# A change to a kernel

A Trainium2 kernel in raw Bass. Each change is traced through the code before it is run; then its result is given, and at the end why.

## The inputs

From the reference program:

~~~python
kernel_name = 'mk_perceiver_d2_seqx_r4_082b63'
~~~

The reference program's inputs, by name, type and shape:

~~~text
x: float32 [8, 64, 512]
ctx_2048: float32 [8, 1601, 512]
itok_BxS_0_1023: int32 [8, 64]
L0_xattn_W_kvc: float32 [512, 128]
L0_xattn_W_dq: float32 [512, 192]
L0_xattn_W_uq: float32 [192, 2048]
L0_xattn_W_qr: float32 [192, 1024]
L0_xattn_W_uk: float32 [128, 2048]
L0_xattn_W_kr: float32 [128, 64]
L0_xattn_W_uv: float32 [128, 2048]
L0_xattn_W_o: float32 [2048, 512]
L0_attn_Wq: float32 [512, 2048]
L0_attn_Wk: float32 [512, 2048]
L0_attn_Wv: float32 [512, 2048]
L0_attn_Wo: float32 [2048, 512]
L0_attn_lambda_init: float32 [16]
L0_ffn_w_gate_up: float32 [4096, 512]
L0_ffn_w_proj: float32 [512, 2048]
L1_xattn_decay: float32 []
L1_xattn_W_in: float32 [512, 512]
L1_xattn_b_in: float32 [512]
L1_xattn_W_out: float32 [512, 512]
L1_xattn_b_out: float32 [512]
L1_xattn_gamma: float32 [512]
L1_xattn_beta: float32 [512]
L1_attn_w_q: float32 [512, 512]
L1_attn_w_k: float32 [128, 512]
L1_attn_w_v: float32 [128, 512]
L1_attn_w_o: float32 [512, 512]
L1_attn_q_gain: float32 [16]
L1_ffn_SU_ug: float32 [512]
L1_ffn_SU_dp: float32 [2048]
L1_ffn_Wscale_ug: float32 [4096]
L1_ffn_Wscale_dp: float32 [512]
L1_ffn_W_up: float32 [2048, 512]
L1_ffn_W_gate: float32 [2048, 512]
L1_ffn_W_down: float32 [512, 2048]
~~~

## The kernel

This version passes the check below. Parts that the changes do not touch are left out, as marked.

~~~python
from contextlib import ExitStack
import numpy as np
import concourse.bass as bass
from concourse import mybir
F32 = mybir.dt.float32
F32R = mybir.dt.float32r
BF16 = mybir.dt.bfloat16
F16 = mybir.dt.float16
I32 = mybir.dt.int32
ALU = mybir.AluOpType
ACT = mybir.ActivationFunctionType
AX = mybir.AxisListType
P = 128
B, S, D = 8, 64, 512
N = B * S
M = N // P
C = D // P
T = 1601
LN_EPS = 1e-5
NEG = -1e30
WIN = 9
LAT, QC, ROPE = 128, 192, 64
H, HD = 16, 128
PAIRS = H // 2
# ... lines 25 to 30 left out
class Chain:
    def __init__(self, eng, sem):
        self.eng, self.sem, self.n, self.base = eng, sem, 0, 0
# ... lines 34 to 37 left out
    def wait(self, back=0):
        self.eng.wait_ge(self.sem, self.base + (self.n - back))
    def loop(self, start, end, body):
        with self.eng.Fori(start, end) as i:
            n0, per = self.n, self.per
            self.base = i * per
            self.n = n0 - start * per
            body(i)
            assert self.n - (n0 - start * per) == per, (self.n - n0 + start * per, per)
        self.base, self.n = 0, n0 + (end - start) * per
# ... lines 48 to 71 left out
class Core:
    def __init__(self, nc, ctx, dram):
        self.nc, self.ctx, self.dram = nc, ctx, dram
        self.recycle_scope, self.recycled = None, None
# ... lines 76 to 80 left out
        self.raw = [self.sb(f"w_raw{k}", [P, 1024], F32) for k in range(4)]
# ... lines 82 to 86 left out
        self.bank = ctx.enter_context(nc.psum_tensor("banks", [P, 8, 512], F32))
# ... lines 88 to 100 left out
    def sb(self, name, shape, dt):
        return self.ctx.enter_context(self.nc.sbuf_tensor(name, shape, dt))
    def sem(self, name, keep=False):
        if self.recycled is None or keep:
            return self.ctx.enter_context(self.nc.semaphore(name))
        sem = self.recycle_scope.enter_context(self.nc.semaphore(name))
        self.recycled.append(sem.num)
        return sem
# ... lines 109 to 111 left out
        for dst, src in pieces:
# ... lines 113 to 116 left out
    def split_low(self, pool, k, n, cols=1024):
        pool.wait_ge(self.split_hi[k], n)
        self.nc.gpsimd.tensor_tensor(self.wl[k][:, 0:cols], self.raw[k][:, 0:cols],
                                     self.wh[k][:, 0:cols].bitcast(F32), ALU.subtract).then_inc(self.split_lo[k], 1)
class Normed:
    def __init__(self, core, scope, name, transposed=True, dt=F32R):
        sb = lambda n, shape, dt: scope.enter_context(core.nc.sbuf_tensor(f"{name}_{n}", shape, dt))
        self.xn = sb("xn", [P, M, D], F32)
        if transposed:
            self.xTh, self.xTl = sb("xT_high", [P, C, N], dt), sb("xT_low", [P, C, N], dt)
            self.high = self.xTh[:, :, :].bitcast(F32) if dt == F32R else self.xTh[:, :, :]
class LayerNorm:
    def __init__(self, core, to, transposed=True, x=None):
        self.to, self.x = to, core.x if x is None else x
        self.c, self.u, self.transposed = core, core.lns, transposed
        core.lns += 1
        self.t = core.lnts
        if transposed:
            core.lnts = self.t + 1
# ... lines 136 to 158 left out
    def scalar(self, act):
        c, nc, u = self.c, self.c.nc, self.u
        act.wait_ge(c.ln_var, u + 1)
        nc.scalar.activation(c.std[:, 1, :], c.std[:, 0, :], ACT.Sqrt).then_inc(c.ln_std, 1)
        if self.transposed:
            for m in range(M):
                act.wait_ge(c.ln_tr, M * self.t + m + 1)
                nc.scalar.copy(self.to.xTh[:, :, m * P:(m + 1) * P],
                               c.bank[:, m % 2, :].rearrange("p (c t) -> p c t", c=C)).then_inc(c.ln_hi, 1)
    def tensor(self, pe):
        c, nc, u = self.c, self.c.nc, self.u
        for m in range(M):
            pe.wait_ge(c.ln_xn, M * u + m + 1)
            if m >= 2:
                pe.wait_ge(c.ln_lo, M * self.t + m - 1)
            for k in range(C):
                ins = nc.tensor.transpose(c.bank[:, m % 2, k * P:(k + 1) * P], self.to.xn[:, m, k * P:(k + 1) * P],
                                          c.ident[:, :])
            ins.then_inc(c.ln_tr, 1)
class ContextSums:
    R, HALF = 12, 6
    BUFS = 4
    def __init__(self, core, scope):
        self.c = core
        nc = core.nc
        sb = lambda name, shape, dt=F32: scope.enter_context(nc.sbuf_tensor("cs_" + name, shape, dt))
# ... lines 185 to 187 left out
        self.rows = [sb(f"rows{n}", [P, self.HALF, D]) for n in range(self.BUFS)]
# ... lines 189 to 201 left out
        sem = lambda name: core.sem("cs_" + name)
# ... lines 203 to 206 left out
        self.wt_done, self.wt_out, self.turned, self.mean_ready = sem("wt_done"), sem("wt_out"), sem("turned"), sem("mean_ready")
        self.s_done, self.s_out, self.memsets = sem("s_done"), sem("s_out"), sem("memsets")
    def sync(self, sp):
# ... lines 210 to 216 left out
        for b in range(B):
            for h in range(2):
# ... lines 219 to 221 left out
                src = d["ctx_2048"][b * T:b * T + P * self.R, :].rearrange("(p r) k -> p r k", p=P)
# ... lines 223 to 226 left out
    def gpsimd(self, pool):
        nc = self.c.nc
        nc.gpsimd.memset(self.ones[:, :], 1.0).then_inc(self.memsets, 1)
        nc.gpsimd.memset(self.col[:, :, 1], 1.0 / T).then_inc(self.memsets, 1)
    def scalar(self, act):
        c, nc = self.c, self.c.nc
        act.wait_ge(self.in_, 16 * 5)
        nc.scalar.activation(self.dec[:, 1:2], self.dec[:, 0:1], ACT.Exp, scale=-1.0).then_inc(self.dec_e, 1)
        for n in range(2):
            for k in range(C):
                act.wait_ge(self.wt_done, C * n + k + 1)
                nc.scalar.copy(self.wT[n][:, k, :], c.bank[:, 2 + k % 2, :]).then_inc(self.wt_out, 1)
    def vector(self, dve, ch):
# ... lines 240 to 260 left out
        turned = c.bank[:, 4, 0:C * B * 2].rearrange("p (c b n) -> p n c b", c=C, n=2)
# ... lines 262 to 316 left out
class SummaryAttention:
    def __init__(self, core, scope, cs):
        self.c, self.cs = core, cs
        self.to = Normed(core, scope, "sa", transposed=False)
        self.z = Normed(core, scope, "sa_z", transposed=False)
        self.ln = LayerNorm(core, self.to, transposed=False)
        self.ln2 = LayerNorm(core, self.z, transposed=False, x=self.to.xn)
        self.gb = scope.enter_context(core.nc.sbuf_tensor("sa_gamma_beta", [P, 2, D], F32))
        self.in_, self.y_done, self.y_ok = core.sem("sa_in"), core.sem("sa_y_done"), core.sem("sa_out")
# ... lines 326 to 329 left out
    def scalar(self, act):
        self.ln.scalar(act)
        self.ln2.scalar(act)
    def tensor(self, pe):
        c, nc = self.c, self.c.nc
        pe.wait_ge(self.cs.s_out, 3)
        for m in range(M):
            nc.tensor.matmul(c.bank[:, m, :], c.onehot[:, m * P:(m + 1) * P], self.cs.summary[:, :], start=True, stop=True).then_inc(self.y_done, 1)
# ... lines 338 to 357 left out
class WindowAttention:
    G, TG = N // 8, 8
    R4 = 4
    KEYS = WIN * 8
    def __init__(self, core, scope, ctxsum):
        self.c, self.cs = core, ctxsum
        nc = core.nc
        sb = lambda scope: (lambda name, shape, dt: scope.enter_context(nc.sbuf_tensor("wa_" + name, shape, dt)))
# ... lines 366 to 414 left out
        sem = lambda name: core.sem("wa_" + name)
# ... lines 416 to 431 left out
        self.y_done, self.y_add, self.inv_ok, self.cs_in, self.kst_out, self.qr_add = (
            sem("y_done"), sem("y_add"), sem("inv_ok"), sem("cs_in"), sem("kst_out"), sem("qr_add"))
# ... lines 434 to 436 left out
    def sync(self, sp):
# ... lines 438 to 449 left out
        def load(i):
            for k, name, w in ((0, "L0_xattn_W_uq", 2 * HD), (1, "L0_xattn_W_qr", 2 * ROPE)):
                src = d[name][:, bass.ds(i * w, w)]
                c.fill(sp, k, f[k] + (k == 0) + 1 + i, [(c.raw[k][:, 0:w], src[0:P, :]), (c.raw[k][:, w:2 * w], src[QC - P:QC, :])])
            c.fill(sp, 2, f[2] + 2 + i, [(c.raw[2][:, 0:2 * HD], d["L0_xattn_W_uk"][:, bass.ds(i * 2 * HD, 2 * HD)])])
# ... lines 455 to 515 left out
    def scalar(self, act):
# ... lines 517 to 569 left out
        R = self.G // 4
# ... lines 571 to 612 left out
    def ids(self, dve, ch):
# ... lines 614 to 653 left out
        wide = lambda a: a.unsqueeze(2).broadcast_to([P, self.G, WIN])
# ... lines 655 to 662 left out
    def vector(self, dve, ch):
# ... lines 664 to 683 left out
        def queries(i, first):
# ... lines 685 to 696 left out
            for q in range(4):
                src, dst = slice(q * 32, q * 32 + 32), slice((q ^ 1) * 32, (q ^ 1) * 32 + 32)
# ... lines 699 to 704 left out
        R = self.G // 4
# ... lines 706 to 748 left out
    def tensor(self, pe):
# ... lines 750 to 837 left out
        R = self.G // 4
        pe.wait_ge(self.qa_out, 2 * PAIRS)
        pe.wait_ge(self.qr_sum, 2 * PAIRS)
# ... lines 841 to 872 left out
        def outputs(i, first, last=False):
            pe.wait_ge(c.split_lo[0], f[0] + 2 + PAIRS + i)
# ... lines 875 to 884 left out
            for m in range(M):
                for h in range(2):
                    v = tuple(t[h][:, m * P:(m + 1) * P] for t in self.vo)
                    ins = mm3(nc, c.bank[:, 4 + m, :], v, tuple(t[:, h * D:(h + 1) * D] for t in (c.wh[3], c.wl[3])),
                              first and h == 0, last and h == 1)
                if last or m == M - 1:
                    ins.then_inc(self.y_done, 1)
        outputs(0, True)
        with pe.Fori(1, PAIRS - 1) as i:
# ... lines 894 to 901 stand in the diff
        self.ln = LayerNorm(core, self.to)
        self.q = sb("da_q", [P, 2, N], F32)
# ... lines 904 to 910 stand in the diff
        self.at = [sb(f"da_at{h}", [P, M, P], F32) for h in range(2)]
        self.oh = [sb(f"da_oh{h}", [P, N], F32R) for h in range(2)]
        self.ol = [sb(f"da_ol{h}", [P, N], F32R) for h in range(2)]
        self.mask = sb("da_mask", [P, S], F32)
        self.lam = sb("da_lam", [P, 3, H], F32)
        sem = lambda name: core.sem("da_" + name)
# ... lines 917 to 921 left out
        self.y_done, self.y_add, self.zero, self.lam_e = sem("y_done"), sem("y_add"), sem("zero"), sem("lam_e")
# ... lines 923 to 928 stand in the diff
        sp.dma_start(self.lam[:, 0, :], d["L0_attn_lambda_init"].unsqueeze(0).broadcast_to([P, H])).then_inc(self.in_, 16)
        ws = [d[n].rearrange("(c p) n -> p c n", p=P) for n in ("L0_attn_Wq", "L0_attn_Wk", "L0_attn_Wv")]
        wo = d["L0_attn_Wo"].rearrange("(h p) n -> p h n", p=P)
        def load(i):
            for k in range(4):
                if k < 3:
                    src = ws[k][:, :, bass.ds(i * 2 * HD, 2 * HD)]
                    dst = c.raw[k][:, :].rearrange("p (c n) -> p c n", c=C)
                    c.fill(sp, k, self.f[k] + 1 + i, [(dst, src)])
# ... lines 938 to 969 stand in the diff
                    act.wait_ge(self.o_done, 2 * i)
# ... lines 971 to 994 stand in the diff
        dve.wait_ge(self.lam_e, 1)
        ch(v.tensor_scalar(self.lam[:, 2, :], self.lam[:, 1, :], 1.0, None, ALU.add))
# ... lines 997 to 1002 left out
        def add_out(i):
# ... lines 1004 to 1010 stand in the diff
                    dve.wait_ge(self.s_done, 2 * i)
                v.tensor_copy(self.k[:, h, :], c.bank[:, h, :]).then_inc(self.k_out, 1)
            for h in range(2):
# ... lines 1014 to 1016 left out
                for p in range(2):
                    rows, keys = slice(p * S, (p + 1) * S), slice(p * S, (p + 1) * S)
                    ch(v.scalar_tensor_tensor(s[rows, :, :], sc[rows, :, keys], A_SCALE,
                                              self.mask[rows, :].unsqueeze(1).broadcast_to([S, 8, S]), ALU.mult, ALU.add))
# ... lines 1021 to 1023 left out
                v.tensor_tensor(s[:, :, :], s[:, :, :], mx[:, :].unsqueeze(2).broadcast_to([P, 8, S]), ALU.subtract).then_inc(self.s_sub, 1)
            if not first:
                add_out(i - 1)
            for h in range(2):
                e, r = self.e[h], self.r[h]
                dve.wait_ge(self.e_done, 2 * i + h + 1)
                ch(v.tensor_reduce(r[:, 0, :], e[:, :, :], AX.X, ALU.add))
# ... lines 1031 to 1033 left out
                ch(v.tensor_scalar(r[:, 1, M:2 * M], r[:, 1, M:2 * M], self.lam[:, 2, bass.ds(i * 2 + h, 1)], None, ALU.mult))
                ch.wait()
                ch(v.tensor_tensor(e[:, :, :], e[:, :, :], r[:, 1, :].unsqueeze(2).broadcast_to([P, 8, S]), ALU.mult))
                ch.wait()
                if not first:
                    dve.wait_ge(self.at_done, 2 * i)
# ... lines 1040 to 1051 stand in the diff
        w = lambda k: (c.wh[k][:, :].rearrange("p (c n) -> p c n", c=C), c.wl[k][:, :].rearrange("p (c n) -> p c n", c=C))
        def project(i):
# ... lines 1054 to 1056 left out
            for m in range(M):
                out = c.bank[:, (0, 1, 6, 7)[m], :]
                if m < 2:
                    self.bank_free(pe, m)
                for h in range(2):
# ... lines 1062 to 1068 stand in the diff
                for h in range(2):
                    if k == 1:
# ... lines 1071 to 1076 stand in the diff
                        ins = mm3(nc, c.bank[:, h, :], (wh[:, j, cols], wl[:, j, cols]), (self.to.xTh[:, j, :], self.to.xTl[:, j, :]), j == 0, j == C - 1)
                    ins.then_inc(self.proj, 1)
            for h in range(2):
# ... lines 1080 to 1083 left out
                for half in range(2):
                    for m in range(M):
                        rows, cols = slice(half * 64, half * 64 + 64), slice(m * P, (m + 1) * P)
                        ins = nc.tensor.matmul(c.bank[:, 2 + 2 * h + half, cols], self.q[rows, h, cols], self.k[rows, h, cols],
# ... lines 1088 to 1102 left out
            for h in range(2):
                pe.wait_ge(self.a_done, 4 * i + 2 * h + 2)
                if not first:
                    pe.wait_ge(self.y_add, M * i)
# ... lines 1107 to 1112 stand in the diff
                for m in range(M):
# ... lines 1114 to 1123 stand in the diff
BF16_EPS32 = float(np.finfo(np.float32).eps)
class TernaryWeights:
    STEPS = 2 * F0 // 512 + C
    GR = 2048 // GROUP
    def __init__(self, core, keep, scope):
        self.c = core
        nc = core.nc
# ... lines 1131 to 1224 stand in the diff
        self.c, self.w = core, weights
        nc = core.nc
        sb = lambda name, shape, dt=F32: scope.enter_context(nc.sbuf_tensor("ff_" + name, shape, dt))
        self.to = Normed(core, scope, "ff", dt=F16)
        self.ln = LayerNorm(core, self.to)
        self.h = sb("h", [P, FT, N])
# ... lines 1231 to 1243 left out
    def gpsimd(self, pool):
        nc = self.c.nc
# ... lines 1246 to 1257 stand in the diff
            pool.wait_ge(self.hh_ok, f + 1)
            nc.gpsimd.tensor_tensor(self.hp[1][f % 2][:, :], self.h[:, f, :], self.hp[0][f % 2][:, :].bitcast(F32), ALU.subtract).then_inc(self.hl_ok, 1)
    def scalar(self, act):
        c, nc = self.c, self.c.nc
        self.ln.scalar(act)
        def round_(i, first):
            for k in range(2):
                act.wait_ge(self.g_done, 2 * i + k + 1)
                if not first:
                    act.wait_ge(self.h_ok, 2 * i - 1 + k)
                nc.scalar.activation(self.e[k][:, :], c.bank[:, 2 * k, :], ACT.Silu).then_inc(self.e_ok, 1)
            for k in range(2):
                act.wait_ge(self.h_ok, 2 * i + k + 1)
                if not first:
                    act.wait_ge(self.acc_ok, 2 * i - 1 + k)
                nc.scalar.activation(self.sq[k][:, :], self.h[:, bass.ds(i * 2 + k, 1), :].rearrange("p a n -> p (a n)"), ACT.Square).then_inc(self.sq_ok, 1)
# ... lines 1274 to 1276 left out
        for f in range(FT):
            if f >= 2:
                act.wait_ge(self.y_done, f - 1)
            act.wait_ge(self.h_ok, FT)
            nc.scalar.copy(self.hp[0][f % 2][:, :], self.h[:, f, :]).then_inc(self.hh_ok, 1)
            nc.scalar.copy(self.wp[f % 2][:, :], self.w.pT[:, f, :]).then_inc(self.wp_ok, 1)
        act.wait_ge(self.var, 1)
        nc.scalar.activation(self.inv[:, 1, :], self.inv[:, 0, :], ACT.Sqrt).then_inc(self.std, 1)
    def vector(self, dve, ch):
        c, nc, v = self.c, self.c.nc, self.c.nc.vector
        self.ln.vector(dve, ch)
        def round_(i):
            for k in range(2):
                h = self.h[:, bass.ds(i * 2 + k, 1), :].rearrange("p a n -> p (a n)")
                dve.wait_ge(self.e_ok, 2 * i + k + 1)
                dve.wait_ge(self.u_done, 2 * i + k + 1)
                v.tensor_tensor(h, self.e[k][:, :], c.bank[:, 2 * k + 1, :], ALU.mult).then_inc(self.h_ok, 1)
# ... lines 1294 to 1296 left out
        v.tensor_scalar(self.inv[:, 0, :], c.bank[:, 0, 0:M], 1.0 / F0, BF16_EPS32, ALU.mult, ALU.add).then_inc(self.var, 1)
# ... lines 1298 to 1300 left out
        dve.wait_ge(self.y_done, FT)
        for m in range(M):
            v.scalar_tensor_tensor(c.x[:, m, :], c.bank[:, 4 + m, :], self.inv[:, 2, m:m + 1], c.x[:, m, :], ALU.mult, ALU.add).then_inc(self.y_ok, 1)
    def tensor(self, pe):
# ... lines 1305 to 1307 left out
        pe.wait_ge(w.t_out, 2 * w.STEPS)
        def round_(i, first):
            for k in range(2):
                for n, done in enumerate((self.g_done, self.u_done)):
                    if not first:
                        pe.wait_ge(self.h_ok, 2 * i - 1 + k)
                    for j in range(C):
                        for part in (self.to.xTh, self.to.xTl):
                            ins = nc.tensor.matmul(c.bank[:, 2 * k + n, :], w.guT[:, j, bass.ds(i * 2 * P + k * P + n * F0, P)], part[:, j, :],
                                                   start=(j == 0 and part is self.to.xTh), stop=(j == C - 1 and part is self.to.xTl))
                    ins.then_inc(done, 1)
# ... lines 1319 to 1329 left out
        pe.wait_ge(self.acc_ok, FT)
# ... lines 1331 to 1333 left out
class Int8Attention:
    NH, KVH, W = 16, 4, 32
# ... lines 1336 to 1340 left out
    def __init__(self, core, keep, scope):
        self.c = core
        nc = core.nc
        def sb(name, shape, dt=F32, s=scope):
            return s.enter_context(nc.sbuf_tensor("ia_" + name, shape, dt))
        NH, W, NB = self.NH, self.W, self.NH + self.KVH
# ... lines 1347 to 1354 left out
        self.to = Normed(core, scope, "ia", transposed=False)
# ... lines 1356 to 1394 left out
    def sync_weights(self, sp):
        d, row = self.c.dram, 0
        for name in ("w_q", "w_k", "w_v", "w_o"):
            src = d["L1_attn_" + name]
# ... lines 1399 to 1465 left out
    def scalar(self, act):
# ... lines 1467 to 1485 left out
        for m in range(M):
# ... lines 1487 to 1489 left out
            for p in range(2):
                rows = slice(p * S, (p + 1) * S)
# ... lines 1492 to 1499 left out
    def vector(self, dve, ch):
# ... lines 1501 to 1536 left out
        for m in range(M):
# ... lines 1538 to 1547 left out
            for a, op in ((0, ALU.add), (1, ALU.subtract)):
                ch(v.tensor_tensor(rq[:, :, a, :], ta[:, 0:NH, a, :], tb[:, 0:NH, 1 - a, :], op))
                wide = lambda t: t.unsqueeze(2).broadcast_to([P, self.KVH, 4, W // 2])
                v.tensor_tensor(rk[:, :, :, a, :], wide(ta[:, NH:, a, :]), wide(tb[:, NH:, 1 - a, :]), op).then_inc(self.rot_ok, 1)
        for m in range(M):
            for p in range(2):
                rows = slice(p * S, (p + 1) * S)
# ... lines 1555 to 1557 left out
                src = c.bank[rows, 0:4, :].rearrange("q b (h k) -> q (b h) k", h=4)[:, :, p * S:(p + 1) * S]
# ... lines 1559 to 1593 left out
    def tensor(self, pe):
# ... lines 1595 to 1619 left out
        def scores(m):
# ... lines 1621 to 1625 left out
            for g in range(4):
                for k in range(C):
                    rows = slice(g * W, (g + 1) * W)
# ... lines 1629 to 1660 left out
class DownWeights:
    def __init__(self, core, keep, scope, banks):
        self.c, self.banks = core, banks
        nc = core.nc
        def sb(name, shape, dt=F32, s=scope):
            return s.enter_context(nc.sbuf_tensor("dw_" + name, shape, dt))
# ... lines 1667 to 1674 left out
        sem = lambda name: core.sem("dw_" + name)
# ... lines 1676 to 1682 left out
    def butterflies(self, eng, ops, ch, e, last):
        eng.wait_ge(self.w_in[e], 16)
        for n in range(4):
            src, dst = (self.w[e][(n + k) % 2][:, :].rearrange("p (n a s) -> p n a s", a=2, s=P << n) for k in range(2))
# ... lines 1687 to 1693 left out
    def gpsimd(self, pool, ch):
        self.butterflies(pool, self.c.nc.gpsimd, ch, C - 1, self.bf_pool)
# ... lines 1696 to 1713 left out
    def scalar(self, act):
        c, nc = self.c, self.c.nc
        for t in range(FT + 1):
            if t < FT:
                act.wait_ge(self.t_done, t + 1)
                if t >= 2:
                    act.wait_ge(self.y_done, t - 1)
                nc.scalar.copy(self.th[t % 2][:, :], c.bank[:, self.banks[t % 2], :]).then_inc(self.t_hi, 1)
            if t:
                act.wait_ge(self.y_done, t)
                nc.scalar.copy(self.wh[:, t - 1, :], c.bank[:, self.banks[2 + (t - 1) % 2], :]).then_inc(self.y_hi, 1)
# ... lines 1725 to 1743 left out
class HadamardFFN:
    def __init__(self, core, scope, down):
        self.c, self.dw = core, down
        nc = core.nc
        sb = lambda name, shape, dt=F32: scope.enter_context(nc.sbuf_tensor("hf_" + name, shape, dt))
        self.to = Normed(core, scope, "hf", transposed=False)
# ... lines 1750 to 1752 left out
        self.raw, self.h_w, self.l_w = core.raw[0:2], core.wh[0:2], core.wl[0:2]
# ... lines 1754 to 1761 left out
        sem = lambda name: core.sem("hf_" + name)
        self.raw_in = [sem(f"raw_in{n}") for n in range(2)]
# ... lines 1764 to 1771 left out
    def sync(self, sp):
# ... lines 1773 to 1777 left out
        def load(i, k, first):
            if not first:
                sp.wait_ge(self.wt_done, 2 * i - 1 + k)
            for n, name in enumerate(("L1_ffn_W_up", "L1_ffn_W_gate")):
                sp.dma_start(self.raw[k][:, n * D:(n + 1) * D], d[name][bass.ds(i * 2 * P + k * P, P), :]).then_inc(self.raw_in[k], 16)
# ... lines 1783 to 1787 left out
    def gpsimd(self, pool):
        nc = self.c.nc
        def low(i, k, first):
            pool.wait_ge(self.hh_ok, 2 * i + k + 1)
            if not first:
                pool.wait_ge(self.y_done, 2 * i - 1 + k)
            nc.gpsimd.tensor_tensor(self.hp[1][k][:, :], self.h[k][:, :], self.hp[0][k][:, :].bitcast(F32), ALU.subtract).then_inc(self.hl_ok, 1)
        for k in range(2):
            low(0, k, True)
        with pool.Fori(1, FT // 2) as i:
            for k in range(2):
                low(i, k, False)
    def scalar(self, act):
# ... lines 1801 to 1808 left out
        def split(t, k, first):
# ... lines 1810 to 1812 left out
            nc.scalar.copy(self.h_w[k][:, :], c.bank[:, 0:2, :].rearrange("p b n -> p (b n)")).then_inc(self.w_hi, 1)
        def tile(i, k, first, last):
# ... lines 1815 to 1818 left out
            nc.scalar.activation(self.e[:, :], c.bank[:, 3, :], ACT.Silu, scale=self.sc[:, 1, bass.ds(t, 1)]).then_inc(self.e_ok, 1)
# ... lines 1820 to 1824 left out
            nc.scalar.copy(self.hp[0][k][:, :], self.h[k][:, :]).then_inc(self.hh_ok, 1)
# ... lines 1826 to 1834 left out
    def vector(self, dve, ch):
# ... lines 1836 to 1849 left out
        for m in range(M):
            dve.wait_ge(self.x_hi, m + 1)
            v.tensor_tensor(self.xp[1][:, :, m * P:(m + 1) * P], c.bank[:, m % 2, :].rearrange("p (c t) -> p c t", c=C),
                            self.xp[0][:, :, m * P:(m + 1) * P].bitcast(F32), ALU.subtract).then_inc(self.x_lo, 1)
        for j in range(C):
            dve.wait_ge(self.xh_hi, j + 1)
            v.tensor_tensor(self.xh[1][:, j, :], c.bank[:, 4 + j, :], self.xh[0][:, j, :].bitcast(F32), ALU.subtract).then_inc(self.xh_lo, 1)
        def split(t, k, first):
# ... lines 1858 to 1860 left out
            v.tensor_tensor(self.l_w[k][:, :], c.bank[:, 0:2, :].rearrange("p b n -> p (b n)"), self.h_w[k][:, :].bitcast(F32), ALU.subtract).then_inc(self.w_lo, 1)
        def tile(i, k, first, last):
# ... lines 1863 to 1866 left out
            v.scalar_tensor_tensor(self.h[k][:, :], c.bank[:, 2, :], self.sc[:, 0, bass.ds(t, 1)], self.e[:, :], ALU.mult, ALU.mult).then_inc(self.h_ok, 1)
# ... lines 1868 to 1878 left out
        dve.wait_ge(self.y_done, FT)
        ch.wait()
        for m in range(M):
# ... lines 1882 to 1885 left out
            v.tensor_tensor(c.x[:, m, :], c.x[:, m, :], self.t[m % 2][:, :], ALU.add).then_inc(self.y_ok, 1)
    def tensor(self, pe):
        c, nc, dw = self.c, self.c.nc, self.dw
        pe.wait_ge(self.tab_in, 64)
        nc.tensor.transpose(c.bank[:, 2, 0:3 * FT], self.scr[:, :], c.ident[0:3 * FT, 0:3 * FT]).then_inc(self.sc_done, 1)
# ... lines 1891 to 1905 left out
        def turn(t, uses, k, first):
            pe.wait_ge(self.raw_in[k], uses)
# ... lines 1908 to 1913 left out
        def down(t, k, first, last=False):
# ... lines 1915 to 1938 left out
        pe.wait_ge(dw.y_lo, FT)
        for k in range(2):
            tile(0, k, True, False)
        with pe.Fori(1, FT // 2 - 1) as i:
            for k in range(2):
                tile(i, k, False, False)
        for k in range(2):
            tile(FT // 2 - 1, k, False, k == 1)
        down(FT - 1, 1, False, True)
def build(nc, dram, out):
    with ExitStack() as ctx:
        core = Core(nc, ctx, dram)
# ... lines 1951 to 1969 stand in the diff
            with ExitStack() as scope:
                heads = Int8Attention(core, keep, scope)
        with ExitStack() as keep:
            with ExitStack() as scope:
                down = DownWeights(core, keep, scope, (0, 1, 2, 3))
            with ExitStack() as scope:
                ffn1 = HadamardFFN(core, scope, down)
# ... lines 1977 to 1983 stand in the diff
            eng.wait_ge(cleared, 1)
        def after_int8_weights(eng):
            eng.wait_ge(heads.wt_out, heads.WT // 2)
            eng.wait_ge(heads.bc_out, 3)
        after_heads = lambda eng: eng.wait_ge(heads.y_ok, M)
        after_down = lambda eng: eng.wait_ge(down.y_lo, FT)
        with nc.Block() as block:
            @block.sync
            def _(sp):
                sp.dma_start(core.ident[:, :], dram["ident"]).then_inc(core.const_in, 16)
                sp.dma_start(core.onehot[:, :], dram["onehot"]).then_inc(core.const_in, 16)
                sp.dma_start(core.x[:, :, :], dram["x"].rearrange("m p d -> p m d")).then_inc(core.x_in, 16)
                sums.sync(sp)
                after_sums(sp)
# ... lines 1998 to 2006 stand in the diff
                heads.sync_weights(sp)
# ... lines 2008 to 2017 left out
            def _(pool):
                ch = Chain(pool, core.pool_step)
                sums.gpsimd(pool)
                after_sums(pool)
                window.gpsimd(pool, ch)
# ... lines 2023 to 2031 stand in the diff
                after_summary(pool)
# ... lines 2033 to 2040 left out
            def _(act):
                act.wait_ge(core.const_in, 32)
                nc.scalar.copy(core.identb[:, :], core.ident[:, :]).then_inc(core.identb_ok, 1)
                sums.scalar(act)
                after_sums(act)
                window.ln.scalar(act)
                window.scalar(act)
                after_window(act)
# ... lines 2049 to 2059 stand in the diff
                after_summary(act)
                heads.scalar_weights(act)
# ... lines 2062 to 2067 left out
            def _(dve):
                ch = Chain(dve, core.dve_step)
                dve.wait_ge(core.x_in, 16)
                sums.vector(dve, ch)
                after_sums(dve)
                window.ids(dve, ch)
                window.ln.vector(dve, ch)
                window.vector(dve, ch)
                after_window(dve)
# ... lines 2077 to 2085 stand in the diff
                after_summary(dve)
                heads.vector_weights(dve, ch)
# ... lines 2088 to 2094 left out
            def _(pe):
                pe.wait_ge(core.const_in, 32)
                pe.wait_ge(core.identb_ok, 1)
                sums.tensor(pe)
                after_sums(pe)
                window.tensor(pe)
                after_window(pe)
# ... lines 2102 to 2109 stand in the diff
                after_summary(pe)
# ... lines 2111 to 2116 left out
def kernel(**inputs):
# ... lines 2118 to 2127 left out
    dram = {n[3:]: nc.dram_tensor(n, a.shape, mybir.dt.from_np(a.dtype), kind="ExternalInput").ap() for n, a in data.items()}
# ... lines 2129 to 2132 left out
~~~

## The check

Each version is built for the chip and then run in the instruction-level simulator with its race detector on. The run must end, and the outputs must be finite and agree with the reference within bounds. A version can fail by a data race, a semaphore race, a deadlock, NaN or inf, wrong values, a read of memory that it has not written, or a refusal by the build. The simulator fills memory that was never written with NaN and refuses most reads of bytes that still belong to an earlier tile. The race detector takes semaphore waits and drains, with what follows from them, as order. Queue order serves between TensorE's matmuls and transposes, except in the row-tile case below; on another engine it does not order a compute instruction's write after an earlier compute instruction's read, whatever the distance. It also counts as data races, when nothing orders them, two engines on one PSUM bank and 32-partition quadrant, reads included; two matmuls from different row tiles of one tiling mode into one bank and quadrant; and two Pool instructions in which different Q7 cores both read or both write the same 16 partitions, the cores being counted from each operand's start partition. A wait on an engine's compute instruction covers its earlier compute instructions. Most reads of SBUF or PSUM bytes last written under another tensor's name are refused, padding included.

## Change 1, to the kernel above

~~~diff
--- before.py
+++ after.py
@@ -894,8 +894,8 @@
             outputs(i, False)
         outputs(PAIRS - 1, False, True)
 class DiffAttention:
-    def __init__(self, core, scope):
-        self.c = core
+    def __init__(self, core, scope, ternary):
+        self.c, self.tw = core, ternary
         nc = core.nc
         sb = lambda name, shape, dt: scope.enter_context(nc.sbuf_tensor(name, shape, dt))
         self.to = Normed(core, scope, "da")
@@ -904,7 +904,7 @@
         self.k = sb("da_k", [P, 2, N], F32)
         self.v = sb("da_v", [P, M, 2 * HD], F32)
         self.s = [sb(f"da_s{h}", [P, 8, S], F32) for h in range(2)]
-        self.e = [sb(f"da_e{h}", [P, 8, S], F32) for h in range(2)]
+        self.e = self.s
         self.mx = [sb(f"da_max{h}", [P, 8], F32) for h in range(2)]
         self.r = [sb(f"da_r{h}", [P, 2, 8], F32) for h in range(2)]
         self.a = [sb(f"da_a{h}", [P, M, P], F32) for h in range(2)]
@@ -923,6 +923,17 @@
         self.f = list(core.fills)
         for k in range(4):
             core.fills[k] += PAIRS
+    SEGMENTS = ((0, 1), (1, 2), (2, 4), (4, 5), (5, 6), (6, 7), (7, 8))
+    @staticmethod
+    def cast(k):
+        return {0: True, 1: True, 2: True, 3: True, 4: False, 5: False}.get(k)
+    def rounds(self, eng, body):
+        for a, b in self.SEGMENTS:
+            if b - a == 1:
+                body(a, a)
+            else:
+                with eng.Fori(a, b) as i:
+                    body(i, a)
     def sync(self, sp):
         c, d = self.c, self.c.dram
         sp.dma_start(self.mask[:, :], d["causal"]).then_inc(self.in_, 16)
@@ -938,32 +949,52 @@
                 else:
                     src = wo[:, bass.ds(i * 2, 2), :]
                     c.fill(sp, k, self.f[k] + 1 + i, [(c.raw[k][:, :].rearrange("p (h n) -> p h n", h=2), src)])
-        load(0)
-        with sp.Fori(1, PAIRS) as i:
+        def round_(i, k):
             load(i)
+            if self.cast(k) is not None:
+                for j in range(2):
+                    self.tw.load(sp, i, j, self.cast(k), k == 0)
+        self.rounds(sp, round_)
     def gpsimd(self, pool):
         nc = self.c.nc
         for h in range(2):
             nc.gpsimd.memset(self.a[h][:, :, :], 0.0).then_inc(self.zero, 1)
-        with pool.Fori(0, PAIRS) as i:
-            for k in range(4):
-                self.c.split_low(pool, k, self.f[k] + 1 + i)
+        for k in range(4):
+            self.c.split_low(pool, k, self.f[k] + 1)
+        def round_(i, n):
+            if self.cast(n) is not None:
+                self.tw.gpsimd(pool, i, 0, n == 0)
+            if n < PAIRS - 1:
+                for k in range(3):
+                    self.c.split_low(pool, k, self.f[k] + 2 + i)
+            if n:
+                self.c.split_low(pool, 3, self.f[3] + 1 + i)
+            if self.cast(n) is not None:
+                self.tw.gpsimd(pool, i, 1, n == 0)
+        self.rounds(pool, round_)
     def scalar(self, act):
         c, nc = self.c, self.c.nc
         act.wait_ge(self.in_, 32)
         nc.scalar.activation(self.lam[:, 1, :], self.lam[:, 0, :], ACT.Exp, scale=-1.0).then_inc(self.lam_e, 1)
         for k in range(4):
             c.split_high(act, k, self.f[k] + 1)
-        def round_(i, first, last):
+        def round_(i, n):
+            first, last, tw = n == 0, n == PAIRS - 1, self.tw
+            cast, turned = self.cast(n), self.cast(n - 1)
+            def quantise(j, part):
+                if cast is not None:
+                    tw.scalar(act, i, j, first, part)
             for h in range(2):
                 act.wait_ge(self.proj, 8 * i + h + 1)
                 if not first:
                     act.wait_ge(self.s_done, 2 * i)
                 nc.scalar.copy(self.q[:, h, :], c.bank[:, h, :]).then_inc(self.q_out, 1)
+            quantise(0, 0)
             if not last:
                 for k in range(2):
                     act.wait_ge(self.proj, 8 * i + 2 * k + 2)
                     c.split_high(act, k, self.f[k] + 2 + i)
+            quantise(0, 1)
             for m in range(M):
                 act.wait_ge(self.proj, 8 * i + 5 + m)
                 if not first:
@@ -971,24 +1002,29 @@
                 nc.scalar.copy(self.v[:, m, :], c.bank[:, m % 2, 0:2 * HD]).then_inc(self.v_out, 1)
             if not last:
                 c.split_high(act, 2, self.f[2] + 2 + i)
+            quantise(0, 2)
             for h in range(2):
                 act.wait_ge(self.s_sub, 2 * i + h + 1)
                 nc.scalar.activation(self.e[h][:, :, :], self.s[h][:, :, :], ACT.Exp).then_inc(self.e_done, 1)
+            quantise(1, 0)
             if not first:
                 act.wait_ge(self.y_done, M * i)
                 c.split_high(act, 3, self.f[3] + 1 + i)
+            quantise(1, 1)
             for h in range(2):
                 act.wait_ge(self.at_done, 2 * i + h + 1)
                 nc.scalar.copy(self.at[h][:, :, :], c.bank[:, 6 + h, :].rearrange("p (m q) -> p m q", m=M)).then_inc(self.at_out, 1)
+            if turned is not None:
+                tw.out(act, i - 1, 0, turned, (0, 1))
             for h in range(2):
                 act.wait_ge(self.o_done, 2 * i + h + 1)
                 if not first:
                     act.wait_ge(self.y_done, M * i)
                 nc.scalar.copy(self.oh[h][:, :], c.bank[:, 2 + 2 * h, :]).then_inc(self.o_hi, 1)
-        round_(0, True, False)
-        with act.Fori(1, PAIRS - 1) as i:
-            round_(i, False, False)
-        round_(PAIRS - 1, False, True)
+            if turned is not None:
+                tw.out(act, i - 1, 1, turned, (0, 1))
+            quantise(1, 2)
+        self.rounds(act, round_)
     def vector(self, dve, ch):
         c, nc = self.c, self.c.nc
         v = nc.vector
@@ -1004,7 +1040,8 @@
             for m in range(M):
                 dve.wait_ge(self.y_done, M * i + m + 1)
                 v.tensor_tensor(c.x[:, m, :], c.x[:, m, :], c.bank[:, (0, 1, 6, 7)[m], :], ALU.add).then_inc(self.y_add, 1)
-        def round_(i, first):
+        def round_(i, n):
+            first = n == 0
             for h in range(2):
                 dve.wait_ge(self.proj, 8 * i + 3 + h)
                 if not first:
@@ -1040,12 +1077,19 @@
                 for p in range(2):
                     rows = slice(p * S, (p + 1) * S)
                     v.tensor_tensor(self.a[h][rows, :, p * S:(p + 1) * S], e[rows, 0:M, :], e[rows, M:2 * M, :], ALU.add).then_inc(self.a_done, 1)
+            if self.cast(n) is not None:
+                self.tw.vector(dve, ch, i, 0, first)
             for h in range(2):
                 dve.wait_ge(self.o_hi, 2 * i + h + 1)
                 v.tensor_tensor(self.ol[h][:, :], c.bank[:, 2 + 2 * h, :], self.oh[h][:, :].bitcast(F32), ALU.subtract).then_inc(self.o_lo, 1)
-        round_(0, True)
-        ch.per = 14
-        ch.loop(1, PAIRS, lambda i: round_(i, False))
+            if self.cast(n) is not None:
+                self.tw.vector(dve, ch, i, 1, first)
+        ch.per = 24
+        for a, b in self.SEGMENTS:
+            if b - a == 1:
+                round_(a, a)
+            else:
+                ch.loop(a, b, lambda i: round_(i, a))
         add_out(PAIRS - 1)
     def tensor(self, pe):
         c, nc = self.c, self.c.nc
@@ -1062,7 +1106,8 @@
                     o = tuple(t[h][:, m * P:(m + 1) * P] for t in (self.oh, self.ol))
                     ins = mm3(nc, out, o, tuple(t[:, h * D:(h + 1) * D] for t in wo), h == 0, h == 1)
                 ins.then_inc(self.y_done, 1)
-        def round_(i, first):
+        def round_(i, n):
+            first, turned = n == 0, self.cast(n - 1)
             self.bank_free = lambda pe, m: pe.wait_ge(self.v_out, 4 * i + 3 + m)
             for k in range(2):
                 pe.wait_ge(c.split_lo[k], self.f[k] + 1 + i)
@@ -1071,6 +1116,8 @@
                         pe.wait_ge(self.q_out, 2 * i + h + 1)
                     elif not first:
                         pe.wait_ge(self.v_out, 4 * i)
+                        if n >= 2 and self.cast(n - 2) is not None:
+                            pe.wait_ge(self.tw.t_out, 4 * (i - 1))
                     wh, wl = w(k)
                     for j in range(C):
                         cols = slice(h * HD, (h + 1) * HD)
@@ -1107,6 +1154,9 @@
                 for m in range(M):
                     ins = nc.tensor.transpose(c.bank[:, 6 + h, m * P:(m + 1) * P], self.a[h][:, m, :], c.ident[:, :])
                 ins.then_inc(self.at_done, 1)
+            if turned is not None:
+                pe.wait_ge(self.y_add, M * i)
+                self.tw.tensor(pe, i - 1, 0, turned, n == 1, (0, 1))
             pe.wait_ge(self.v_out, 4 * i + 4)
             for h in range(2):
                 pe.wait_ge(self.at_out, 2 * i + h + 1)
@@ -1114,10 +1164,10 @@
                     ins = nc.tensor.matmul(c.bank[:, 2 + 2 * h, m * P:(m + 1) * P], self.v[:, m, h * HD:(h + 1) * HD], self.at[h][:, m, :],
                                            start=True, stop=True)
                 ins.then_inc(self.o_done, 1)
+            if turned is not None:
+                self.tw.tensor(pe, i - 1, 1, turned, False, (0, 1))
         pe.wait_ge(c.ln_lo, M * self.ln.t + M)
-        round_(0, True)
-        with pe.Fori(1, PAIRS) as i:
-            round_(i, False)
+        self.rounds(pe, round_)
         project(PAIRS - 1)
 F0, GROUP = 4 * D, 64
 FT = F0 // P
@@ -1131,94 +1181,93 @@
         sb = lambda name, shape, dt, s=scope: s.enter_context(nc.sbuf_tensor("tw_" + name, shape, dt))
         self.guT = sb("guT", [P, C, 2 * F0], BF16, keep)
         self.pT = sb("pT", [P, FT, D], BF16, keep)
-        self.raw = [sb(f"raw{n}", [P, 2048], F32) for n in range(2)]
+        self.raw = sb("raw", [P, 2048], F32)
         self.w = [sb(f"w{n}", [P, 2048], BF16) for n in range(2)]
         self.sg = [sb(f"sg{n}", [P, 2048], BF16) for n in range(2)]
         self.ab = [sb(f"abs{n}", [P, 2048], BF16) for n in range(2)]
-        self.m = sb("m", [P, 2048], BF16)
-        self.ms = sb("ms", [P, 2048], BF16)
-        self.hat = [sb(f"hat{n}", [P, 2048], BF16) for n in range(2)]
-        self.dq = sb("dq", [P, 2048], BF16)
         self.q = [sb(f"q{n}", [P, 2048], BF16) for n in range(2)]
         self.sum = sb("sum", [P, 2, self.GR], F32)
         self.scale = sb("scale", [P, self.GR], BF16)
         self.thr = sb("thr", [P, self.GR], F32)
         sem = lambda name: core.sem("tw_" + name)
-        self.raw_in = [sem(f"raw_in{n}") for n in range(2)]
+        self.raw_in = sem("raw_in")
         self.cast, self.hat_ok, self.d_ok, self.q_ok, self.t_done, self.t_out = (sem(n) for n in ("cast", "hat", "d", "q", "t_done", "t_out"))
-    def load(self, sp, s):
-        d, n = self.c.dram, s % 2
-        if s >= 2:
-            sp.wait_ge(self.cast, 3 * (s - 1))
-        if s < self.STEPS - C:
-            src = d["L0_ffn_w_gate_up"].rearrange("(s q p) k -> s p q k", p=P, q=4)[s]
-            sp.dma_start(self.raw[n][:, :].rearrange("p (q k) -> p q k", q=4), src).then_inc(self.raw_in[n], 16)
+    def load(self, sp, i, j, rows, first):
+        d, s = self.c.dram, i * 2 + j
+        if j or not first:
+            sp.wait_ge(self.cast, 3 * s - 2)
+        if rows:
+            for q in range(4):
+                src = d["L0_ffn_w_gate_up"][bass.ds(s * 512 + q * P, P), :]
+                sp.dma_start(self.raw[:, q * D:(q + 1) * D], src).then_inc(self.raw_in, 16)
         else:
-            t = s - (self.STEPS - C)
-            sp.dma_start(self.raw[n][:, :], d["L0_ffn_w_proj"][t * P:(t + 1) * P, :]).then_inc(self.raw_in[n], 16)
-    def scalar(self, act, s):
-        nc, n = self.c.nc, s % 2
-        act.wait_ge(self.raw_in[n], 16 * (s // 2 + 1))
-        if s >= 2:
-            act.wait_ge(self.q_ok, s - 1)
-        nc.scalar.copy(self.w[n][:, :], self.raw[n][:, :]).then_inc(self.cast, 1)
-        act.wait_ge(self.cast, 3 * s + 1)
-        nc.scalar.activation(self.ab[n][:, :], self.w[n][:, :], ACT.Abs).then_inc(self.cast, 1)
-        nc.scalar.activation(self.sg[n][:, :], self.w[n][:, :], ACT.Sign).then_inc(self.cast, 1)
-    def vector(self, dve, ch, s):
-        v, n = self.c.nc.vector, s % 2
+            for q in range(4):
+                src = d["L0_ffn_w_proj"][bass.ds((s - (self.STEPS - C)) * P, P), q * D:(q + 1) * D]
+                sp.dma_start(self.raw[:, q * D:(q + 1) * D], src).then_inc(self.raw_in, 16)
+    def scalar(self, act, i, j, first, part):
+        nc, s = self.c.nc, i * 2 + j
+        if part == 0:
+            act.wait_ge(self.raw_in, 64 * (s + 1))
+            if not first:
+                act.wait_ge(self.q_ok, s - 1)
+            nc.scalar.copy(self.w[j][:, :], self.raw[:, :]).then_inc(self.cast, 1)
+        elif part == 1:
+            act.wait_ge(self.cast, 3 * s + 1)
+            nc.scalar.activation(self.ab[j][:, :], self.w[j][:, :], ACT.Abs).then_inc(self.cast, 1)
+        else:
+            nc.scalar.activation(self.sg[j][:, :], self.w[j][:, :], ACT.Sign).then_inc(self.cast, 1)
+    def vector(self, dve, ch, i, j, first):
+        v, s = self.c.nc.vector, i * 2 + j
         dve.wait_ge(self.cast, 3 * s + 2)
         by = lambda a: a.rearrange("p (g k) -> p g k", k=GROUP)
         wide = lambda a: a.unsqueeze(2).broadcast_to([P, self.GR, GROUP])
-        ch(v.tensor_reduce(self.sum[:, 0, :], by(self.ab[n][:, :]), AX.X, ALU.add))
+        ch(v.tensor_reduce(self.sum[:, 0, :], by(self.ab[j][:, :]), AX.X, ALU.add))
         ch.wait()
         ch(v.tensor_scalar(self.scale[:, :], self.sum[:, 0, :], 1.0 / GROUP, 1e-8, ALU.mult, ALU.max))
         ch.wait()
         ch(v.tensor_scalar(self.thr[:, :], self.scale[:, :], 257.0 / 512.0, None, ALU.mult))
         ch.wait()
-        ch(v.tensor_tensor(by(self.m[:, :]), by(self.ab[n][:, :]), wide(self.thr[:, :]), ALU.is_gt))
-        ch.wait()
-        ch(v.tensor_tensor(by(self.ms[:, :]), by(self.m[:, :]), wide(self.scale[:, :]), ALU.mult))
+        a = self.ab[j][:, :]
+        ch(v.tensor_tensor(by(a), by(a), wide(self.thr[:, :]), ALU.is_gt))
+        ch.wait()
+        ch(v.tensor_tensor(by(a), by(a), wide(self.scale[:, :]), ALU.mult))
         ch.wait()
         dve.wait_ge(self.cast, 3 * s + 3)
-        if s >= 2:
-            dve.wait_ge(self.d_ok, s - 1)
-        v.tensor_tensor(self.hat[n][:, :], self.ms[:, :], self.sg[n][:, :], ALU.mult).then_inc(self.hat_ok, 1)
-    def gpsimd(self, pool, s):
-        g, n = self.c.nc.gpsimd, s % 2
+        v.tensor_tensor(a, a, self.sg[j][:, :], ALU.mult).then_inc(self.hat_ok, 1)
+    def gpsimd(self, pool, i, j, first):
+        g, s = self.c.nc.gpsimd, i * 2 + j
         pool.wait_ge(self.hat_ok, s + 1)
-        if s:
-            pool.wait_ge(self.q_ok, s)
-        g.tensor_tensor(self.dq[:, :], self.hat[n][:, :], self.w[n][:, :], ALU.subtract).then_inc(self.d_ok, 1)
+        a = self.ab[j][:, :]
+        g.tensor_tensor(a, a, self.w[j][:, :], ALU.subtract).then_inc(self.d_ok, 1)
         pool.wait_ge(self.d_ok, s + 1)
-        if s >= 2:
+        if not first:
             pool.wait_ge(self.t_done, 2 * (s - 1))
-        g.tensor_tensor(self.q[n][:, :], self.w[n][:, :], self.dq[:, :], ALU.add).then_inc(self.q_ok, 1)
-    def tensor(self, pe, s, banks):
-        c, nc, n = self.c, self.c.nc, s % 2
+        g.tensor_tensor(self.q[j][:, :], self.w[j][:, :], a, ALU.add).then_inc(self.q_ok, 1)
+    def tensor(self, pe, i, j, rows, first, banks):
+        c, nc, s = self.c, self.c.nc, i * 2 + j
         pe.wait_ge(self.q_ok, s + 1)
-        q = self.q[n][:, :]
+        q = self.q[j][:, :]
         for h in range(2):
-            if s or h:
-                pe.wait_ge(self.t_out, 2 * s + h - 1) if len(banks) == 1 else (pe.wait_ge(self.t_out, 2 * s + h - 1) if 2 * s + h > 1 else None)
-            out = c.bank[:, banks[h % len(banks)], :].bitcast(BF16)
+            if not first:
+                pe.wait_ge(self.t_out, 2 * s + h - 1)
+            out = c.bank[:, banks[h], :].bitcast(BF16)
             for k in range(8):
-                if s < self.STEPS - C:
+                if rows:
                     at = (k % 4) * D + (2 * h + k // 4) * P
                 else:
                     at = (8 * h + k) * P
                 ins = nc.tensor.transpose(out[:, k * P:(k + 1) * P], q[:, at:at + P], self.c.identb[:, :])
             ins.then_inc(self.t_done, 1)
-    def out(self, act, s, banks):
-        c, nc = self.c, self.c.nc
+    def out(self, act, i, j, rows, banks):
+        c, nc, s = self.c, self.c.nc, i * 2 + j
         for h in range(2):
             act.wait_ge(self.t_done, 2 * s + h + 1)
-            src = c.bank[:, banks[h % len(banks)], :].bitcast(BF16)
-            if s < self.STEPS - C:
-                ins = nc.scalar.copy(self.guT[:, 2 * h:2 * h + 2, s * 512:(s + 1) * 512], src.rearrange("p (c n) -> p c n", c=2))
+            src = c.bank[:, banks[h], :].bitcast(BF16)
+            if rows:
+                ins = nc.scalar.copy(self.guT[:, 2 * h:2 * h + 2, bass.ds(s * 512, 512)], src.rearrange("p (c n) -> p c n", c=2))
             else:
                 t = s - (self.STEPS - C)
-                ins = nc.scalar.copy(self.pT[:, 8 * h:8 * h + 8, t * P:(t + 1) * P], src.rearrange("p (f n) -> p f n", f=8))
+                ins = nc.scalar.copy(self.pT[:, 8 * h:8 * h + 8, bass.ds(t * P, P)], src.rearrange("p (f n) -> p f n", f=8))
             ins.then_inc(self.t_out, 1)
 class TernaryFFN:
     def __init__(self, core, scope, weights):
@@ -1246,12 +1295,14 @@
         nc.gpsimd.memset(self.acc[:, :], 0.0).then_inc(self.fixed, 1)
         nc.gpsimd.memset(self.ones[:, :], 1.0).then_inc(self.fixed, 1)
         pool.wait_ge(self.fixed, 2)
-        def square(i, k):
+        def square(i, k, first=False):
             pool.wait_ge(self.sq_ok, 2 * i + k + 1)
-            if k or not (isinstance(i, int) and i == 0):
+            if k or not first:
                 pool.wait_ge(self.acc_ok, 2 * i + k)
             nc.gpsimd.tensor_tensor(self.acc[:, :], self.acc[:, :], self.sq[k][:, :], ALU.add).then_inc(self.acc_ok, 1)
-        with pool.Fori(0, FT // 2) as i:
+        for k in range(2):
+            square(0, k, True)
+        with pool.Fori(1, FT // 2) as i:
             for k in range(2):
                 square(i, k)
         for f in range(FT):
@@ -1951,19 +2002,19 @@
         ready = core.sem("out_stored")
         with ExitStack() as scope:
             sums = ContextSums(core, scope)
-        with ExitStack() as scope, ExitStack() as sems:
-            core.recycle_scope, core.recycled = sems, []
-            window = WindowAttention(core, scope, sums)
-            scope.close()
-            diff = DiffAttention(core, scope)
-        first_sems, core.recycled = core.recycled, None
+        with ExitStack() as keep:
+            with ExitStack() as sems:
+                core.recycle_scope, core.recycled = sems, []
+                with ExitStack() as scope:
+                    window = WindowAttention(core, scope, sums)
+                with ExitStack() as scope:
+                    ternary = TernaryWeights(core, keep, scope)
+                    diff = DiffAttention(core, scope, ternary)
+            first_sems, core.recycled = core.recycled, None
+            with ExitStack() as scope:
+                ffn0 = TernaryFFN(core, scope, ternary)
         assert first_sems == list(range(first_sems[0], first_sems[0] + len(first_sems)))
         cleared = core.sem("first_sems_cleared")
-        with ExitStack() as keep:
-            with ExitStack() as scope:
-                ternary = TernaryWeights(core, keep, scope)
-            with ExitStack() as scope:
-                ffn0 = TernaryFFN(core, scope, ternary)
         with ExitStack() as scope:
             summary = SummaryAttention(core, scope, sums)
         with ExitStack() as keep:
@@ -1977,7 +2028,6 @@
         after_sums = lambda eng: eng.wait_ge(sums.s_out, 3)
         after_window = lambda eng: eng.wait_ge(window.y_add, M)
         after_diff = lambda eng: eng.wait_ge(diff.y_add, M * PAIRS)
-        after_ternary = lambda eng: eng.wait_ge(ternary.t_out, 2 * ternary.STEPS)
         after_ffn0 = lambda eng: eng.wait_ge(ffn0.y_ok, M)
         def after_summary(eng):
             eng.wait_ge(summary.y_ok, M)
@@ -1998,9 +2048,6 @@
                 window.sync(sp)
                 after_window(sp)
                 diff.sync(sp)
-                after_diff(sp)
-                for s in range(ternary.STEPS):
-                    ternary.load(sp, s)
                 after_ffn0(sp)
                 summary.sync(sp)
                 after_summary(sp)
@@ -2023,9 +2070,6 @@
                 after_window(pool)
                 diff.gpsimd(pool)
                 after_diff(pool)
-                for s in range(ternary.STEPS):
-                    ternary.gpsimd(pool, s)
-                after_ternary(pool)
                 ffn0.gpsimd(pool)
                 after_ffn0(pool)
                 pool.sem_clear(range(first_sems[0], first_sems[-1] + 1)).then_inc(cleared, 1)
@@ -2049,11 +2093,6 @@
                 diff.ln.scalar(act)
                 diff.scalar(act)
                 after_diff(act)
-                for s in range(ternary.STEPS + 1):
-                    if s < ternary.STEPS:
-                        ternary.scalar(act, s)
-                    if s:
-                        ternary.out(act, s - 1, (2, 3))
                 ffn0.scalar(act)
                 after_ffn0(act)
                 summary.scalar(act)
@@ -2077,9 +2116,6 @@
                 diff.ln.vector(dve, ch)
                 diff.vector(dve, ch)
                 after_diff(dve)
-                for s in range(ternary.STEPS):
-                    ternary.vector(dve, ch, s)
-                after_ternary(dve)
                 ffn0.vector(dve, ch)
                 after_ffn0(dve)
                 summary.vector(dve, ch)
@@ -2102,8 +2138,6 @@
                 diff.ln.tensor(pe)
                 diff.tensor(pe)
                 after_diff(pe)
-                for s in range(ternary.STEPS):
-                    ternary.tensor(pe, s, (2, 3))
                 ffn0.tensor(pe)
                 after_ffn0(pe)
                 summary.tensor(pe)
~~~

### Trace

1. Hunks in order.
   - `DiffAttention` takes `ternary`, and `self.e = self.s` drops 2 × 2 KiB.
   - `SEGMENTS`, `cast` and `rounds` are added. Rounds 0, 1, 4, 5, 6, 7 are static and 2..3 are one `Fori`.
   - SP, Pool, ACT, DVE and PE rounds interleave ternary steps, with transposes in banks 0 and 1. `ch.per` goes from 14 to 24.
   - `TernaryWeights`: one `raw` loaded by four DMAs per step, `m`, `ms`, `hat` and `dq` folded into `ab`, one `raw_in`.
   - `TernaryFFN.gpsimd` peels `square(0, k)`.
   - `build`: ternary lives beside diff with recycled semaphores, ffn0 is built before `cleared`. The separate ternary phases, `after_ternary`, and SP's `after_diff` go.

2. Step count: `STEPS` = 4096/512 + 4 = 12. Rounds 0..5 run two steps each. `cast` is True for rounds 0..3 (s = 0..7 < 8) and False for 4, 5 (s = 8..11). In the `Fori` n = 2 stands for 2 and 3: `cast(2)` and `cast(3)` are True, as are `cast(1)`, `cast(2)` for `turned`, and `cast(0)`, `cast(1)` for the bank wait. Round 6 turns step pair 5, and round 7 gets None. The frozen n is right in both trips.

3. Loads. Step s waits `cast` ≥ 3s-2 = 3(s-1)+1, the copy of step s-1, so the single `raw` is free. ACT waits `raw_in` ≥ 64(s+1). The next four DMAs start only after that copy, so no later DMA can fill the count. Rows s·512+q·128 land in columns q·512, as the old rearrange put them; the projection's four column pieces also match.

4. `w[j]`, `ab[j]`, `sg[j]` reuse. Part 0 waits `q_ok` ≥ s-1, which is step s-2's final add. That add reads `w[j]` and `ab[j]`, and follows `d_ok`, `hat_ok`, and so the read of `sg[j]`. Parts 1 and 2 come later on ACT, and the wait on `cast` ≥ 3s+1 covers the copy they read.

5. In-place chain on `ab`. The reduce, scale, threshold, compare and multiply are each followed by `ch.wait()`. The last multiply increments `hat_ok`; Pool waits it, subtracts in place, then waits `d_ok` ≥ s+1 before adding. Does `sum`, `scale` or `thr` get overwritten early by the next step? Each last reader has a `ch.wait()` after it. Values and dtypes match the removed buffers. All Pool operands are SBUF from partition 0.

6. Chain count. Each `vector` call adds five `ch` instructions, two calls ten: 14 + 10 = 24. Only rounds 2..3 use `ch.loop`, and both cast. `loop` sets n to n0 - 48 with base 24·i and leaves n0 + 48, so the assertion holds.

7. `e` is `s`. Exp waits `s_sub` and works in place. Could the next round's mask-add into `s` run against the previous round's reads of `e` by the `a` additions, both on VectorE? Those additions increment `a_done`; PE waits 4i+2h+2, transposes, ACT copies `at`, PE makes `o_done`, ACT makes `o_hi`, and DVE waits `o_hi` ≥ 2i+2 before the next round. The order comes from waits.

8. Banks 0 and 1. In round i, PE waits `y_add` ≥ 4i before the first transposes, so `add_out(i-1)` has read project(i-1). Step s, half h waits `t_out` ≥ 2s+h-1: for s = 1, 1 and 2, the reads of the same banks by step 0. Step 0 skips it with `n == 1`. Next round's Q projection waits `t_out` ≥ 4(i-1): round 2 needs 4 (steps 0, 1), round 3 needs 8, round 7 needs 24. Round 1 has no earlier ternary use. ACT reads one bank while PE fills the other, so the engine-against-engine PSUM collision in the Trainium skill's PSUM page does not arise. A 2-byte transpose clears the bank's bits, but no accumulation group in bank 0 or 1 is open there.

9. `q[j]` reuse: Pool waits `t_done` ≥ 2(s-1). At s = 2 that is 2, given by PE round 1; at s = 3 it is 4, at the end of PE round 1.

10. Deadlock, round i. ACT's `quantise(0,0)` needs SP's load(i,0), issued after `load(i)`. SP's load(i,1) needs that copy, then `load(i+1)` feeds ACT's `split_high` for slots 0 and 1, placed after `quantise(0,0)`. The fill guards are left out; if slot 3 waits its previous low split, that is Pool's in round i, and SP has by then issued everything ACT needs in round i.
    Pool's first ternary call waits DVE after `a_done`, then `t_done` from PE round i. PE there needs only low splits Pool made in round i-1. PE's second transposes need `q_ok` 2i, from the end of Pool round i-1. DVE's second call needs `quantise(1,2)`, which follows `tw.out(i-1,1)`, and that needs no later DVE work. No cycle appears.

11. Low splits: initial calls give f+1; rounds 0..6 give f+2+i for slots 0..2, ending at f+8; slot 3 gets f+1+i in rounds 1..7. This agrees with ACT's sequence and with `project(PAIRS - 1)`.

12. Removed waits. Does `after_diff` cover ternary? Final `y_add` 32 follows `project(7)`, behind PE's `t_out` ≥ 24 in round 7, which implies the last `q_ok`, `d_ok`, `hat_ok` and `cast`. SP skips `after_diff` but waits `after_ffn0`; its earlier `cast` waits precede DMAs whose data lead to `y_ok`. Pool's clear therefore follows every wait on recycled semaphores. The visible allocations still give one run of numbers; how the builder reissues freed ones is not printed.

13. Space in bytes per partition: ternary kept 49152; ternary scope 5·8192 + 256 + 64 + 128 = 41408; diff 24576 + 8·4096 + 640 = 57984. Core raw, high and low splits are 49152, if the split tiles have the size their slices show; x is 8192, and the identities 768. That is 206656 of about 212992. A 512-column onehot (2048) and summary (2048) give 210752. Other core tensors are left out, so the total cannot be closed.

14. `square`: k = 0 skips the wait, k = 1 waits `acc_ok` ≥ 1, trips 1..7 wait 2i+k. Counts are unchanged.

15. Weighing: no printed line gives a race, a cycle or a wrong value. The riskiest access is the transposes into banks 0 and 1 between attention's own uses, closed by `pe.wait_ge(self.y_add, M * i)` and `pe.wait_ge(self.tw.t_out, 4 * (i - 1))`. The remaining doubt is space and unseen lines; the forecast is a pass.

Verdict before the run: it passes the check (chance of passing: 77 in 100).

### Result

The version passed the check.

## Why change 1 passed

A near version failed with a semaphore race:

~~~text
SemaphoreRace: Pool (I-859) clears semaphore 223:da_y_add from 32 to 0 and is not ordered after SP (I-378)'s wait for it >= 32, which this update can make false again: on hardware the wait may pass before that, after it, or never.
~~~

From that version to this one:

~~~diff
--- before.py
+++ after.py
@@ -2049,5 +2049,4 @@
                 after_window(sp)
                 diff.sync(sp)
-                after_diff(sp)
                 after_ffn0(sp)
                 summary.sync(sp)
~~~

The change could most easily have broken at `pool.sem_clear(...)`, which resets the recycled semaphores, `da_y_add` among them. Pool clears after `after_ffn0(pool)`, so every engine's wait on a recycled semaphore must lie before work that leads to `ffn0.y_ok`.

In the earlier kernel SP's `after_diff(sp)` met this. It preceded the `ternary.load` DMAs, whose data fed the feed-forward weights, so `y_ok` implied that SP had passed the wait.

The change moves those loads into `diff.sync`. Had `after_diff(sp)` stayed, only `after_ffn0(sp)` would follow it, and nothing SP issues between them feeds `y_ok`. The near version kept it, and the message names that pair: Pool's clear of `da_y_add` from 32 to 0 against SP's wait for 32 (M * PAIRS = 4 * 8).

Dropping the line leaves SP's printed `cast` waits ahead of loads that reach `y_ok`. ACT, DVE and PE keep `after_diff` before feed-forward work that `y_ok` needs; Pool's own wait precedes its clear.

The rule, from the message: a clear must be ordered after each wait it can make false again. The message adds that on hardware the wait may pass before the clear, after it, or never; that is not run.

The trace in hindsight. Step 12 decided it: SP "skips `after_diff` but waits `after_ffn0`", and its earlier `cast` waits precede DMAs that lead to `y_ok`. That is exactly the difference from the near version, though the step does not say that keeping the wait would have raced. Recounts hold: `y_add` 32, `t_out` 24 at round 7's Q projection, 24 chain instructions in each looped round, and 206656 then 210752 bytes.

Step 13 left the space total open because core tensors are not printed; the pass settles that the build fits. Step 12's single run of semaphore numbers also rested on the builder, and the build's assertion held. Step 10's fill guards are left out; the completed run settles that no deadlock arose there.

To carry over. When a change moves the work that followed a wait on a semaphore that is later cleared, check that something the waiting engine issues after that wait still leads to the clear; if nothing does, the leftover wait races with the clear.
